# DLRM top tower: embedding lookups, pairwise products, three-layer MLP

A Trainium2 kernel in raw Bass, and a series of changes to it. Each change is traced through the code, then its result is given.

The kernel works in halves of 256 samples, each made of two tiles of 128. Small tables are staged in SBUF, split into `tab_hi` and `tab_lo` and selected by one-hot matmuls, while the other tables are gathered by indirect DMA into `emb` and transposed on the tensor engine; both paths end in `embT`. The tensor engine multiplies groups of four samples into `gram`, the scalar engine copies the result to `inter`, and the sync queue stores the diagonal blocks to the DRAM tensor `grams` and, sharing the last tile with the scalar and GpSimd queues, loads them back as `packed` rows for the MLP. The four banks of `work` rotate in the order that `take` computes, with `filled` (the one-hot selections aside) and `freed` counting their uses. Other ordering between engines also comes from semaphores, such as `onehot_ready`, `grammed`, `extracted`, `stored` and `y_stored`.

## The inputs

The reference program's inputs, by name, type and shape:

~~~text
r_bottom_mlp_out: float32 [2048, 128]
ids: int32 [2048, 27]
tbl_0: float32 [1250, 128]
tbl_1: float32 [1250, 128]
tbl_2: float32 [125000, 128]
tbl_3: float32 [1250, 128]
tbl_4: float32 [1000, 128]
tbl_5: float32 [1250, 128]
tbl_6: float32 [12500, 128]
tbl_7: float32 [1000, 128]
tbl_8: float32 [1250, 128]
tbl_9: float32 [1000, 128]
tbl_10: float32 [1250, 128]
tbl_11: float32 [1000, 128]
tbl_12: float32 [1000, 128]
tbl_13: float32 [1250, 128]
tbl_14: float32 [1250, 128]
tbl_15: float32 [1000, 128]
tbl_16: float32 [1250, 128]
tbl_17: float32 [12500, 128]
tbl_18: float32 [12500, 128]
tbl_19: float32 [12500, 128]
tbl_20: float32 [1000, 128]
tbl_21: float32 [1250, 128]
tbl_22: float32 [12500, 128]
tbl_23: float32 [1250, 128]
tbl_24: float32 [1000, 128]
tbl_25: float32 [12500, 128]
tbl_26: float32 [12500, 128]
W_top1: float32 [607, 512]
b_top1: float32 [512]
W_top2: float32 [512, 256]
b_top2: float32 [256]
W_top3: float32 [256, 1]
~~~

## The kernel

This version passes the check below.

~~~python
from contextlib import ExitStack
import concourse.bass as bass
from concourse import mybir
F32 = mybir.dt.float32
F32R = mybir.dt.float32r
I32 = mybir.dt.int32
U32 = mybir.dt.uint32
ALU = mybir.AluOpType
ACT = mybir.ActivationFunctionType
P = 128
QUADS = 4
QS = P // QUADS
HALF = 2 * P
BANK = 512
BANKS = 4
SELECTED = 10
SPAN = 8
RING = 3
TILE_SLOTS = 2
STAGE = 3
def table_chunks(rows):
    chunks = -(-rows // P)
    while rows % chunks:
        chunks += 1
    return rows // chunks, chunks
def dlrm_tower(nc, bottom, ids, sel_ids, gather_tables, select_tables, w_top1, b_top1, w_top2, b_top2, w_top3, out):
    B, D = bottom.shape
    NGA, NSEL = len(gather_tables), len(select_tables)
    NF = NGA + NSEL
    HALVES = B // HALF
    TILES = 2 * HALVES
    PAIRS = NF * (NF - 1) // 2
    H1, H2 = w_top1.shape[1], w_top2.shape[1]
    M1, M2 = H1 // P, H2 // P
    QN = HALF // QUADS
    assert D == P and w_top1.shape[0] == D + PAIRS + D and NF < QS and M1 == 4 and M2 == 2
    NG = NF - 1
    PAIR_ROWS = [min(P, PAIRS - a) for a in range(0, PAIRS, P)]
    CH = len(PAIR_ROWS)
    X_ORDER = [CH] + list(reversed(range(CH)))
    X_ROWS = PAIR_ROWS + [D]
    PACKS = []
    for f in range(1, NF):
        k, g = f * (f - 1) // 2, 0
        while g < f:
            n = min(f - g, P - k % P)
            PACKS.append((f, g, n, k // P, k % P))
            k, g = k + n, g + n
    PACKS.sort(key=lambda pack: -pack[3])
    PACKS_OF = [len([pack for pack in PACKS if pack[3] == c]) for c in range(CH)]
    POOL_PACKS_OF = [len([pack for pack in PACKS[2::3] if pack[3] == c]) for c in range(CH)]
    assert CH == 3
    NGR = -(-NGA // 4)
    GROUPS = [list(range(g * NGA // NGR, (g + 1) * NGA // NGR)) for g in range(NGR)]
    shapes = sorted({t.shape[0] for t in select_tables})
    FOURS = []
    for rows in shapes:
        of_shape = [i for i in range(NSEL) if select_tables[i].shape[0] == rows]
        FOURS += [(of_shape[a:a + 4],) + table_chunks(rows) for a in range(0, len(of_shape), 4)]
    K = FOURS[0][1]
    assert all(k == K for _, k, _ in FOURS) and all(four[-1] - four[0] == len(four) - 1 for four, _, _ in FOURS)
    CHUNKS = [table_chunks(t.shape[0])[1] for t in select_tables]
    CHUNK_AT = [sum(CHUNKS[:i]) for i in range(NSEL)]
    TABLE_ORDER = [i for four, _, _ in FOURS for i in four]
    ONEHOTS = [(j, c) for j, (_, _, chunks) in enumerate(FOURS) for c in range(chunks)]
    ROW_IDS = sorted({c for _, _, c in FOURS})
    ROW_AT = {c: sum(x for x in ROW_IDS if x < c) for c in ROW_IDS}
    NOH = len(ONEHOTS)
    GRAMS = P // QUADS // SPAN
    ROWS = QUADS * NF
    COLS = QUADS * NG
    use, fill, used, upto = {}, {}, [0] * BANKS, {}
    def take(*key):
        n = use["next"] = use.get("next", -1) + 1
        use[key] = (n % BANKS, used[n % BANKS])
        used[n % BANKS] += 1
        if key[0] != "select":
            fill[key] = len(fill) + 1
        upto[key] = list(used)
    def take_mlp(h, *layers):
        for layer in layers:
            for m in range({"mlp1": 2, "mlp2": M2, "mlp3": 1}[layer]):
                take(layer, h, m)
    for h in range(HALVES):
        for j, (four, _, _) in enumerate(FOURS):
            for b in range(-(-len(four) // 2)):
                take("select", h, j, b)
        for g in range(NGR):
            take("rows", 2 * h, g)
        if h:
            take_mlp(h - 1, "mlp1")
        take("bottom", h)
        for g in range(NGR):
            take("rows", 2 * h + 1, g)
        if h:
            take_mlp(h - 1, "mlp2", "mlp3")
    take_mlp(HALVES - 1, "mlp1", "mlp2", "mlp3")
    ids_v = ids.rearrange("(n p) f -> p n f", p=P)
    bottom_v = bottom.rearrange("(m b p) d -> m p b d", b=HALF // P, p=P)
    out_v = out.rearrange("(m s t b) one -> m t s (b one)", s=QUADS, t=2, b=QS)
    grams = nc.dram_tensor("grams", [TILES, QUADS, NF, NG, QS], F32, kind="Internal").ap()
    with ExitStack() as ctx:
        def sb(name, shape, dt=F32):
            return ctx.enter_context(nc.sbuf_tensor(name, shape, dt))
        def sem(name):
            return ctx.enter_context(nc.semaphore(name))
        ident = sb("ident", [P, P])
        row_id = sb("row_id", [P, sum(ROW_IDS)], I32)
        row_idf = sb("row_idf", [P, sum(ROW_IDS)])
        ids_all = sb("ids_all", [P, TILES, NGA], I32)
        ids_bc = sb("ids_bc", [P, NSEL, HALF], I32)
        onehot = sb("onehot", [P, RING, 4 * HALF], F32R)
        tab_hi = sb("tab_hi", [P, sum(CHUNKS), D], F32R)
        tab_lo = sb("tab_lo", [P, sum(CHUNKS), D], F32R)
        emb = sb("emb", [P, TILE_SLOTS, NGA, D])
        embT = sb("embT", [P, 2, P, NF])
        inter = sb("inter", [P, COLS, QS])
        packed = sb("packed", [P, CH, HALF])
        bot = sb("bot", [P, HALF // P, D])
        x_hi = sb("x_hi", [P, CH + 1, HALF], F32R)
        x_lo = sb("x_lo", [P, CH + 1, HALF], F32R)
        w1_hi = sb("w1_hi", [P, CH + 1, H1], F32R)
        w1_lo = sb("w1_lo", [P, CH + 1, H1], F32R)
        w2 = sb("w2", [P, M1, H2])
        w3 = sb("w3", [P, M2])
        b1 = sb("b1", [P, M1])
        b2 = sb("b2", [P, M2])
        h1 = sb("h1", [P, M1, HALF])
        h2 = sb("h2", [P, M2, HALF])
        y = sb("y", [1, HALF])
        longest, short = max(CHUNKS) * D, min(CHUNKS) * D
        whole = inter[:, :, :].rearrange("p c n -> p (c n)")
        stage = [whole[:, 0:longest], h1[:, :, :].rearrange("p m n -> p (m n)"), whole[:, longest:2 * longest]]
        assert 2 * longest <= COLS * QS and short <= M1 * HALF and all(CHUNKS[i] * D <= short for n, i in enumerate(TABLE_ORDER) if n % STAGE == 1)
        w1_raw = [h1[:, :, :].rearrange("p m n -> p (m n)").rearrange("p (c n) -> p c n", n=H1),
                  h2[:, :, :].rearrange("p (o m) n -> p o (m n)", o=1)]
        w1_bot = [packed[:, 0:2, :].rearrange("p c n -> p (c n)"), h2[:, :, :].rearrange("p m n -> p (m n)")]
        work = ctx.enter_context(nc.psum_tensor("work", [P, BANKS, BANK], F32))
        gram = ctx.enter_context(nc.psum_tensor("gram", [P, 2, SPAN, P], F32))
        ids_loaded = [sem("ids_loaded_first"), sem("ids_loaded_rest")]
        ids_bc_loaded = sem("ids_bc_loaded")
        row_id_ready = sem("row_id_ready")
        row_idf_ready = sem("row_idf_ready")
        ident_zeroed = sem("ident_zeroed")
        ident_ready = sem("ident_ready")
        table_staged = [sem(f"table_staged_{i}") for i in range(STAGE)]
        table_hi = sem("table_hi")
        table_lo = sem("table_lo")
        w1_bot_loaded = sem("w1_bot_loaded")
        w1_loaded = sem("w1_loaded")
        w1_bot_summed = sem("w1_bot_summed")
        w1_hi_ready = sem("w1_hi_ready")
        w1_split = sem("w1_split")
        weights_loaded = sem("weights_loaded")
        gathered = [[sem(f"gathered_{t}_{g}") for g in range(NGR)] for t in range(TILE_SLOTS)]
        onehot_ready = sem("onehot_ready")
        onehot_used = sem("onehot_used")
        filled = sem("filled")
        freed = [sem(f"freed_{b}") for b in range(BANKS)]
        grammed = sem("grammed")
        extracted = sem("extracted")
        stored = sem("stored")
        packs_loaded = [sem(f"packs_loaded_{c}") for c in range(CH)]
        packs_pool = [sem(f"packs_pool_{c}") for c in range(CH)]
        packed_hi_ready = sem("packed_hi_ready")
        packed_split = sem("packed_split")
        bot_loaded = sem("bot_loaded")
        bottom_hi_ready = sem("bottom_hi_ready")
        y_stored = sem("y_stored")
        block = ctx.enter_context(nc.Block())
        def bank(*key):
            return work[:, use[key][0], :]
        def is_filled(eng, *key):
            eng.wait_ge(filled, fill[key])
        def is_freed(eng, *key):
            eng.wait_ge(freed[use[key][0]], use[key][1] + 1)
        def freeing(*key):
            return freed[use[key][0]]
        def by_tile(*key):
            return bank(*key)[:, 0:HALF].rearrange("d (s t b) -> d t s b", s=QUADS, t=2)
        def load_packs(eng, t, packs, loaded):
            for f, g, n, c, k in packs:
                eng.dma_start(packed[k:k + n, c, t % 2 * P:(t % 2 + 1) * P].rearrange("k (s n) -> k s n", s=QUADS),
                              grams[t, :, f, g:g + n, :].rearrange("s k n -> k s n")).then_inc(loaded[c], 16)
        @block.sync
        def _(sp):
            sp.dma_start(ids_all[:, 0:2, :], ids_v[:, 0:2, :]).then_inc(ids_loaded[0], 16)
            for n, i in enumerate(TABLE_ORDER):
                if n >= STAGE:
                    sp.wait_ge(table_lo, n - STAGE + 1)
                k, chunks = table_chunks(select_tables[i].shape[0])
                for part in (slice(0, k // 16 * 16), slice(k // 16 * 16, k)):
                    sp.dma_start(stage[n % STAGE][part, 0:chunks * D],
                                 select_tables[i].rearrange("(p c) d -> p (c d)", c=chunks)[part, :]).then_inc(table_staged[n % STAGE], 16)
                if n == 0:
                    sp.dma_start(ids_bc[:, :, :], sel_ids[0].to_broadcast([P, NSEL, HALF])).then_inc(ids_bc_loaded, 16)
                if n == 1:
                    sp.dma_start(ids_all[:, 2:, :], ids_v[:, 2:, :]).then_inc(ids_loaded[1], 16)
            sp.dma_start(bot[:, :, :], bottom_v[0]).then_inc(bot_loaded, 16)
            sp.wait_ge(w1_split, 1)
            for c, k in enumerate(PAIR_ROWS):
                sp.dma_start(w1_raw[c // 2][0:k, c % 2, :], w_top1[D + c * P:D + c * P + k, :]).then_inc(w1_loaded, 16)
            def store(t):
                sp.wait_ge(extracted, (t + 1) * GRAMS)
                for q in range(QUADS):
                    sp.dma_start(grams[t, q, 1:NF, :, :], inter[q * NF + 1:(q + 1) * NF, q * NG:(q + 1) * NG, :]).then_inc(stored, 16)
                sp.wait_ge(stored, 16 * QUADS * (t + 1))
            for h in range(HALVES):
                if h + 1 < HALVES:
                    sp.wait_ge(onehot_ready, (h + 1) * NOH)
                    sp.dma_start(ids_bc[:, :, :], sel_ids[h + 1].to_broadcast([P, NSEL, HALF])).then_inc(ids_bc_loaded, 16)
                store(2 * h)
                if h:
                    sp.wait_ge(packed_split, CH * h)
                load_packs(sp, 2 * h, PACKS, packs_loaded)
                if h + 1 < HALVES:
                    is_filled(sp, "bottom", h)
                    sp.dma_start(bot[:, :, :], bottom_v[h + 1]).then_inc(bot_loaded, 16)
                store(2 * h + 1)
                load_packs(sp, 2 * h + 1, PACKS if h + 1 < HALVES else PACKS[0::3], packs_loaded)
            sp.wait_ge(y_stored, 16 * HALVES)
        @block.gpsimd
        def _(pool):
            for c in ROW_IDS:
                pool.iota(row_id[:, ROW_AT[c]:ROW_AT[c] + c], pattern=[[1, c]], base=0, channel_multiplier=c).then_inc(row_id_ready, 1)
            pool.wait_ge(ident_zeroed, 1)
            pool.affine_select(out=ident[:, :], in_=ident[:, :], compare_op=ALU.not_equal, fill=1.0,
                               base=0, pattern=[[-1, P]], channel_multiplier=1).then_inc(ident_ready, 1)
            pool.wait_ge(ids_loaded[0], 16)
            for t in range(TILES):
                if t == 2:
                    pool.wait_ge(ids_loaded[1], 16)
                for g, features in enumerate(GROUPS):
                    if t >= TILE_SLOTS:
                        is_filled(pool, "rows", t - TILE_SLOTS, g)
                    for f in features:
                        pool.indirect_dma_start(
                            out=emb[:, t % TILE_SLOTS, f, :], out_offset=None, in_=gather_tables[f],
                            in_offset=bass.IndirectOffsetOnAxis(ap=ids_all[:, t, f:f + 1].bitcast(U32), axis=0),
                        ).then_inc(gathered[t % TILE_SLOTS][g], 16)
            pool.wait_ge(packed_split, CH * (HALVES - 1))
            pool.wait_ge(stored, 16 * QUADS * TILES)
            load_packs(pool, TILES - 1, PACKS[2::3], packs_pool)
        @block.tensor
        def _(pe):
            def take_bank(*key):
                b, n = use[key]
                if n:
                    pe.wait_ge(freed[b], n)
                return work[:, b, :]
            def select(h, j):
                four, k, chunks = FOURS[j]
                banks = [take_bank("select", h, j, b) for b in range(-(-len(four) // 2))]
                for c in range(chunks):
                    at = h * NOH + ONEHOTS.index((j, c))
                    pe.wait_ge(onehot_ready, at + 1)
                    for i, f in enumerate(four):
                        if h == 0 and c == 0:
                            pe.wait_ge(table_lo, TABLE_ORDER.index(f) + 1)
                        out = banks[i // 2][:, i % 2 * HALF:(i % 2 + 1) * HALF]
                        for part in (tab_hi, tab_lo):
                            mm = nc.tensor.matmul(out, part[0:k, CHUNK_AT[f] + c, :], onehot[0:k, at % RING, i * HALF:(i + 1) * HALF],
                                                  start=(c == 0 and i % 2 == 0 and part is tab_hi),
                                                  stop=(c == chunks - 1 and part is tab_lo), skip_group_check=True)
                    mm.then_inc(onehot_used, 1)
            def rows(t):
                for g, features in enumerate(GROUPS):
                    pe.wait_ge(gathered[t % TILE_SLOTS][g], (t // TILE_SLOTS + 1) * 16 * len(features))
                    out = take_bank("rows", t, g)
                    for j, f in enumerate(features):
                        last = nc.tensor.transpose(out[:, j * P:(j + 1) * P], emb[:, t % TILE_SLOTS, f, :], ident[:, :])
                    last.then_inc(filled, 1)
            def products(t, us):
                for b, n in enumerate(upto["rows", t, NGR - 1]):
                    pe.wait_ge(freed[b], n)
                for u in us:
                    n = t * GRAMS + u
                    if n >= 2:
                        pe.wait_ge(extracted, n - 1)
                    for q in range(SPAN):
                        a = (u * SPAN + q) * QUADS
                        four = embT[:, t % 2, a:a + QUADS, :]
                        last = nc.tensor.matmul(gram[0:ROWS, n % 2, q, 0:COLS], four.rearrange("d s f -> d (s f)"),
                                                four[:, :, 0:NG], start=True, stop=True)
                    last.then_inc(grammed, 1)
            def bottom_rows(h):
                pe.wait_ge(bot_loaded, (h + 1) * 16)
                out = take_bank("bottom", h)
                for b in range(HALF // P):
                    last = nc.tensor.transpose(out[:, b * P:(b + 1) * P], bot[:, b, :], ident[:, :])
                last.then_inc(filled, 1)
            def mlp1(h):
                if h == 0:
                    pe.wait_ge(w1_split, 3)
                blocks = [take_bank("mlp1", h, m // 2)[:, m % 2 * HALF:(m % 2 + 1) * HALF] for m in range(M1)]
                for n, c in enumerate(X_ORDER):
                    k = X_ROWS[c]
                    if c == CH:
                        is_freed(pe, "bottom", h)
                    else:
                        pe.wait_ge(packed_split, h * CH + n)
                    for m, out in enumerate(blocks):
                        cols = slice(m * P, (m + 1) * P)
                        nc.tensor.matmul(out, w1_hi[0:k, c, cols], x_hi[0:k, c, :], start=(n == 0 and m % 2 == 0), stop=False, skip_group_check=True)
                        nc.tensor.matmul(out, w1_hi[0:k, c, cols], x_lo[0:k, c, :], start=False, stop=False, skip_group_check=True)
                        last = nc.tensor.matmul(out, w1_lo[0:k, c, cols], x_hi[0:k, c, :], start=False, stop=(n == CH), skip_group_check=True)
                        if n == CH and m % 2:
                            last.then_inc(filled, 1)
            def mlp2(h):
                if h == 0:
                    pe.wait_ge(weights_loaded, 16 * 4)
                for m in range(M2):
                    out = take_bank("mlp2", h, m)[:, 0:HALF]
                    for c in range(M1):
                        if m == 0:
                            is_freed(pe, "mlp1", h, c // 2)
                        last = nc.tensor.matmul(out, w2[:, c, m * P:(m + 1) * P], h1[:, c, :], start=(c == 0), stop=(c == M1 - 1))
                    last.then_inc(filled, 1)
            def mlp3(h):
                out = take_bank("mlp3", h, 0)[0:1, 0:HALF]
                for c in range(M2):
                    is_freed(pe, "mlp2", h, c)
                    last = nc.tensor.matmul(out, w3[:, c:c + 1], h2[:, c, :], start=(c == 0), stop=(c == M2 - 1))
                last.then_inc(filled, 1)
            pe.wait_ge(ident_ready, 1)
            for h in range(HALVES):
                for j in range(len(FOURS)):
                    select(h, j)
                rows(2 * h)
                products(2 * h, range(GRAMS))
                if h:
                    mlp1(h - 1)
                bottom_rows(h)
                rows(2 * h + 1)
                if h:
                    mlp2(h - 1)
                products(2 * h + 1, range(2))
                if h:
                    mlp3(h - 1)
                products(2 * h + 1, range(2, GRAMS))
            mlp1(HALVES - 1)
            mlp2(HALVES - 1)
            mlp3(HALVES - 1)
        def rows_out(eng, copy, t, g):
            f, k = GROUPS[g][0], len(GROUPS[g])
            is_filled(eng, "rows", t, g)
            copy(embT[:, t % 2, :, f:f + k],
                 bank("rows", t, g)[:, 0:k * P].rearrange("d (f n) -> d n f", n=P)).then_inc(freeing("rows", t, g), 1)
        @block.vector
        def _(dve):
            dve.memset(ident[:, :], 0.0).then_inc(ident_zeroed, 1)
            dve.wait_ge(row_id_ready, len(ROW_IDS))
            nc.vector.tensor_copy(row_idf[:, :], row_id[:, :]).then_inc(row_idf_ready, 1)
            dve.wait_ge(row_idf_ready, 1)
            def split_table(n):
                i = TABLE_ORDER[n]
                rows = slice(CHUNK_AT[i], CHUNK_AT[i] + CHUNKS[i])
                dve.wait_ge(table_hi, n + 1)
                nc.vector.tensor_tensor(tab_lo[0:K, rows, :].rearrange("p c d -> p (c d)"), stage[n % STAGE][0:K, 0:CHUNKS[i] * D],
                                        tab_hi[0:K, rows, :].rearrange("p c d -> p (c d)").bitcast(F32), ALU.subtract).then_inc(table_lo, 1)
            def one_hot(h, n):
                j, c = ONEHOTS[n]
                four, k, chunks = FOURS[j]
                at = h * NOH + n
                if n == 0:
                    dve.wait_ge(ids_bc_loaded, 16 * (h + 1))
                if at >= RING:
                    dve.wait_ge(onehot_used, at - RING + 1)
                nc.vector.tensor_scalar(onehot[0:k, at % RING, 0:len(four) * HALF],
                                        ids_bc[0:k, four[0]:four[-1] + 1, :].rearrange("p i n -> p (i n)"),
                                        row_idf[0:k, ROW_AT[chunks] + c:ROW_AT[chunks] + c + 1], None, ALU.is_equal).then_inc(onehot_ready, 1)
            def split_w1_bottom():
                dve.wait_ge(w1_bot_loaded, 32)
                nc.vector.tensor_tensor(w1_bot[0], w1_bot[0], w1_bot[1], ALU.add).then_inc(w1_bot_summed, 1)
                dve.wait_ge(w1_bot_summed, 1)
                nc.vector.tensor_copy(w1_hi[:, CH, :], w1_bot[0]).then_inc(w1_hi_ready, 1)
                dve.wait_ge(w1_hi_ready, 1)
                nc.vector.tensor_tensor(w1_lo[:, CH, :], w1_bot[0], w1_hi[:, CH, :].bitcast(F32), ALU.subtract).then_inc(w1_split, 1)
            def split_w1():
                dve.wait_ge(w1_loaded, 16 * CH)
                parts = [(PAIR_ROWS[1], slice(0, 2), w1_raw[0]), (PAIR_ROWS[2], slice(2, 3), w1_raw[1])]
                for k, cs, raw in parts:
                    nc.vector.tensor_copy(w1_hi[0:k, cs, :], raw[0:k, :, :]).then_inc(w1_hi_ready, 1)
                for n, (k, cs, raw) in enumerate(parts):
                    dve.wait_ge(w1_hi_ready, n + 2)
                    nc.vector.tensor_tensor(w1_lo[0:k, cs, :], raw[0:k, :, :], w1_hi[0:k, cs, :].bitcast(F32), ALU.subtract).then_inc(w1_split, 1)
            def split_packed(h):
                for n, c in enumerate(X_ORDER[1:]):
                    k = X_ROWS[c]
                    dve.wait_ge(packed_hi_ready, h * CH + n + 1)
                    nc.vector.tensor_tensor(x_lo[0:k, c, :], packed[0:k, c, :], x_hi[0:k, c, :].bitcast(F32), ALU.subtract).then_inc(packed_split, 1)
            def split_bottom(h):
                dve.wait_ge(bottom_hi_ready, h + 1)
                nc.vector.tensor_tensor(x_lo[:, CH, :].rearrange("d (t s b) -> d t s b", t=2, s=QUADS), by_tile("bottom", h),
                                        x_hi[:, CH, :].bitcast(F32).rearrange("d (t s b) -> d t s b", t=2, s=QUADS), ALU.subtract).then_inc(freeing("bottom", h), 1)
            tables = 0
            for h in range(HALVES):
                for n in range(NOH):
                    if h == 0 and ONEHOTS[n][1] == 0:
                        for _ in FOURS[ONEHOTS[n][0]][0]:
                            split_table(tables)
                            tables += 1
                    one_hot(h, n)
                for g in range(1, NGR, 2):
                    rows_out(dve, nc.vector.tensor_copy, 2 * h, g)
                if h:
                    split_packed(h - 1)
                else:
                    split_w1_bottom()
                    split_w1()
                split_bottom(h)
                for g in range(1, NGR, 2):
                    rows_out(dve, nc.vector.tensor_copy, 2 * h + 1, g)
            split_packed(HALVES - 1)
        @block.scalar
        def _(act):
            for n, i in enumerate(TABLE_ORDER):
                rows = slice(CHUNK_AT[i], CHUNK_AT[i] + CHUNKS[i])
                act.wait_ge(table_staged[n % STAGE], 32 * (n // STAGE + 1))
                nc.scalar.copy(tab_hi[0:K, rows, :].rearrange("p c d -> p (c d)"), stage[n % STAGE][0:K, 0:CHUNKS[i] * D]).then_inc(table_hi, 1)
            act.dma_start(w1_bot[0], w_top1[0:D, :]).then_inc(w1_bot_loaded, 16)
            act.dma_start(w1_bot[1], w_top1[D + PAIRS:, :]).then_inc(w1_bot_loaded, 16)
            act.dma_start(w2[:, :, :], w_top2.rearrange("(c p) n -> p c n", p=P)).then_inc(weights_loaded, 16)
            with nc.allow_non_contiguous_dma(reason="a few hundred elements"):
                act.dma_start(w3[:, :], w_top3.rearrange("(c p) one -> p (c one)", p=P)).then_inc(weights_loaded, 16)
                act.dma_start(b1[:, :], b_top1.rearrange("(c p) -> p c", p=P)).then_inc(weights_loaded, 16)
                act.dma_start(b2[:, :], b_top2.rearrange("(c p) -> p c", p=P)).then_inc(weights_loaded, 16)
            def select_out(h, j):
                four, k, chunks = FOURS[j]
                act.wait_ge(onehot_used, h * NOH + max(x for x, one in enumerate(ONEHOTS) if one[0] == j) + 1)
                for b in range(-(-len(four) // 2)):
                    two = four[2 * b:2 * b + 2]
                    f, n = NGA + two[0], len(two)
                    nc.scalar.copy(embT[:, :, :, f:f + n], bank("select", h, j, b)[:, 0:n * HALF].rearrange("d (f i p) -> d i p f", f=n, p=P)
                                   ).then_inc(freeing("select", h, j, b), 1)
            def extract(t, u):
                n = t * GRAMS + u
                act.wait_ge(grammed, n + 1)
                if t:
                    act.wait_ge(stored, 16 * QUADS * t)
                nc.scalar.copy(inter[0:ROWS, :, u * SPAN:(u + 1) * SPAN],
                               gram[0:ROWS, n % 2, :, 0:COLS].rearrange("f q g -> f g q")).then_inc(extracted, 1)
            def round_packed(h):
                if h:
                    is_filled(act, "mlp1", h - 1, 1)
                for c in X_ORDER[1:]:
                    k = X_ROWS[c]
                    by_pool = POOL_PACKS_OF[c] if h + 1 == HALVES else 0
                    act.wait_ge(packs_loaded[c], 16 * (2 * PACKS_OF[c] * (h + 1) - by_pool))
                    if by_pool:
                        act.wait_ge(packs_pool[c], 16 * by_pool)
                    nc.scalar.copy(x_hi[0:k, c, :], packed[0:k, c, :]).then_inc(packed_hi_ready, 1)
            def round_bottom(h):
                is_filled(act, "bottom", h)
                nc.scalar.copy(x_hi[:, CH, :].rearrange("d (t s b) -> d t s b", t=2, s=QUADS), by_tile("bottom", h)).then_inc(bottom_hi_ready, 1)
            def relu1(h):
                if h == 0:
                    act.wait_ge(weights_loaded, 16 * 4)
                for m in range(M1):
                    if m % 2 == 0:
                        is_filled(act, "mlp1", h, m // 2)
                    last = nc.scalar.activation(h1[:, m, :], bank("mlp1", h, m // 2)[:, m % 2 * HALF:(m % 2 + 1) * HALF], ACT.Relu, bias=b1[:, m:m + 1])
                    if m % 2:
                        last.then_inc(freeing("mlp1", h, m // 2), 1)
            def relu2(h):
                for m in range(M2):
                    is_filled(act, "mlp2", h, m)
                    nc.scalar.activation(h2[:, m, :], bank("mlp2", h, m)[:, 0:HALF], ACT.Relu, bias=b2[:, m:m + 1]).then_inc(freeing("mlp2", h, m), 1)
            def result(h):
                is_filled(act, "mlp3", h, 0)
                if h:
                    act.wait_ge(y_stored, 16 * h)
                nc.scalar.copy(y[:, :], bank("mlp3", h, 0)[0:1, 0:HALF]).then_inc(freeing("mlp3", h, 0), 1)
                is_freed(act, "mlp3", h, 0)
                act.dma_start(out_v[h], y[:, :].rearrange("o (t s b) -> o t s b", t=2, s=QUADS)).then_inc(y_stored, 16)
            for h in range(HALVES):
                if h:
                    act.wait_ge(grammed, 2 * h * GRAMS)
                for j in range(len(FOURS)):
                    select_out(h, j)
                for g in range(0, NGR, 2):
                    rows_out(act, nc.scalar.copy, 2 * h, g)
                extract(2 * h, 0)
                if h:
                    round_packed(h - 1)
                for u in range(1, GRAMS):
                    extract(2 * h, u)
                if h:
                    relu1(h - 1)
                round_bottom(h)
                for g in range(0, NGR, 2):
                    rows_out(act, nc.scalar.copy, 2 * h + 1, g)
                if h:
                    relu2(h - 1)
                for u in range(GRAMS):
                    extract(2 * h + 1, u)
                    if h and u == 1:
                        result(h - 1)
            last = HALVES - 1
            act.wait_ge(packed_split, CH * last)
            act.wait_ge(stored, 16 * QUADS * TILES)
            load_packs(act, TILES - 1, PACKS[1::3], packs_loaded)
            round_packed(last)
            relu1(last)
            relu2(last)
            result(last)
NF = 27
D = 128
def kernel(**inputs):
    import numpy as _np
    import concourse.bacc as _bacc
    from concourse import mybir as _mybir
    from concourse.bass_utils import run_bass_kernel_spmd as _run
    nc = _bacc.Bacc("TRN2", target_bir_lowering=False, num_devices=1)
    arrays = {}
    def take(name, a):
        a = _np.ascontiguousarray(a)
        arrays[f"in_{name}"] = a
        return nc.dram_tensor(f"in_{name}", a.shape, _mybir.dt.from_np(a.dtype), kind="ExternalInput").ap()
    by_rows = sorted(range(NF), key=lambda f: (inputs[f"tbl_{f}"].shape[0], f))
    selected = sorted(by_rows[:SELECTED])
    gathered = sorted(by_rows[SELECTED:])
    order = gathered + selected
    w = _np.asarray(inputs["W_top1"])
    pairs = [(max(order[f], order[g]), min(order[f], order[g])) for f in range(NF) for g in range(f)]
    at = [D + a * (a - 1) // 2 + b for a, b in pairs]
    w = _np.concatenate([w[:D], w[_np.array(at)], w[D + len(at):]])
    ids = _np.asarray(inputs["ids"])
    ids = ids.reshape(-1, QUADS, HALF // P, QS, NF).transpose(0, 2, 3, 1, 4).reshape(ids.shape)
    sel_ids = ids[:, selected].reshape(-1, HALF, SELECTED).transpose(0, 2, 1)
    sel_ids = _np.concatenate([sel_ids, _np.zeros_like(sel_ids[:1])])[:, None]
    args = [take("bottom", inputs["r_bottom_mlp_out"]), take("ids", ids[:, gathered]), take("sel_ids", sel_ids),
            [take(f"tbl_{f}", inputs[f"tbl_{f}"]) for f in gathered],
            [take(f"tbl_{f}", inputs[f"tbl_{f}"]) for f in selected], take("W_top1", w)]
    args += [take(n, inputs[n]) for n in ("b_top1", "W_top2", "b_top2", "W_top3")]
    out = nc.dram_tensor("out_0", (ids.shape[0], 1), F32, kind="ExternalOutput").ap()
    dlrm_tower(nc, *args, out)
    r = _run(nc, [arrays], core_ids=[0])
    return r.results[0]["out_0"]
~~~

## The check

Each version is built for the chip and then run in the instruction-level simulator with its race detector on. The run must end, and the outputs must be finite and agree with the reference within bounds. A version can fail by a data race (a PSUM bank conflict among them), a semaphore race, a deadlock, NaN or inf, wrong values, a read of memory that it has not written, or a refusal by the build. The simulator fills memory that was never written with NaN and refuses most reads of bytes that still belong to an earlier tile.

## Change 1, to the kernel above

This one passes the check and is taken as given; a later change starts from it.

~~~diff
--- before.py
+++ after.py
@@ -13,7 +13,7 @@
 HALF = 2 * P
 BANK = 512
 BANKS = 4
-SELECTED = 10
+SELECTED = 9
 SPAN = 8
 RING = 3
 TILE_SLOTS = 2
@@ -129,9 +129,9 @@
         h2 = sb("h2", [P, M2, HALF])
         y = sb("y", [1, HALF])
         longest, short = max(CHUNKS) * D, min(CHUNKS) * D
+        assert longest + 2 * short <= COLS * QS and all(CHUNKS[i] * D <= short for n, i in enumerate(TABLE_ORDER) if n % STAGE != 2)
         whole = inter[:, :, :].rearrange("p c n -> p (c n)")
-        stage = [whole[:, 0:longest], h1[:, :, :].rearrange("p m n -> p (m n)"), whole[:, longest:2 * longest]]
-        assert 2 * longest <= COLS * QS and short <= M1 * HALF and all(CHUNKS[i] * D <= short for n, i in enumerate(TABLE_ORDER) if n % STAGE == 1)
+        stage = [whole[:, 0:short], whole[:, short:2 * short], whole[:, 2 * short:2 * short + longest]]
         w1_raw = [h1[:, :, :].rearrange("p m n -> p (m n)").rearrange("p (c n) -> p c n", n=H1),
                   h2[:, :, :].rearrange("p (o m) n -> p o (m n)", o=1)]
         w1_bot = [packed[:, 0:2, :].rearrange("p c n -> p (c n)"), h2[:, :, :].rearrange("p m n -> p (m n)")]
@@ -205,6 +205,9 @@
                 for q in range(QUADS):
                     sp.dma_start(grams[t, q, 1:NF, :, :], inter[q * NF + 1:(q + 1) * NF, q * NG:(q + 1) * NG, :]).then_inc(stored, 16)
                 sp.wait_ge(stored, 16 * QUADS * (t + 1))
+            def store_y(h):
+                is_freed(sp, "mlp3", h, 0)
+                sp.dma_start(out_v[h], y[:, :].rearrange("o (t s b) -> o t s b", t=2, s=QUADS)).then_inc(y_stored, 16)
             for h in range(HALVES):
                 if h + 1 < HALVES:
                     sp.wait_ge(onehot_ready, (h + 1) * NOH)
@@ -216,8 +219,11 @@
                 if h + 1 < HALVES:
                     is_filled(sp, "bottom", h)
                     sp.dma_start(bot[:, :, :], bottom_v[h + 1]).then_inc(bot_loaded, 16)
+                if h:
+                    store_y(h - 1)
                 store(2 * h + 1)
                 load_packs(sp, 2 * h + 1, PACKS if h + 1 < HALVES else PACKS[0::3], packs_loaded)
+            store_y(HALVES - 1)
             sp.wait_ge(y_stored, 16 * HALVES)
         @block.gpsimd
         def _(pool):
@@ -471,8 +477,6 @@
                 if h:
                     act.wait_ge(y_stored, 16 * h)
                 nc.scalar.copy(y[:, :], bank("mlp3", h, 0)[0:1, 0:HALF]).then_inc(freeing("mlp3", h, 0), 1)
-                is_freed(act, "mlp3", h, 0)
-                act.dma_start(out_v[h], y[:, :].rearrange("o (t s b) -> o t s b", t=2, s=QUADS)).then_inc(y_stored, 16)
             for h in range(HALVES):
                 if h:
                     act.wait_ge(grammed, 2 * h * GRAMS)
~~~

## Change 2, to the kernel above

~~~diff
--- before.py
+++ after.py
@@ -67,8 +67,10 @@
     ROW_AT = {c: sum(x for x in ROW_IDS if x < c) for c in ROW_IDS}
     NOH = len(ONEHOTS)
     GRAMS = P // QUADS // SPAN
-    ROWS = QUADS * NF
-    COLS = QUADS * NG
+    TWO = QUADS // 2
+    SIDE = P // 2
+    ROWS = SIDE + TWO * NF
+    COLS = TWO * NG
     use, fill, used, upto = {}, {}, [0] * BANKS, {}
     def take(*key):
         n = use["next"] = use.get("next", -1) + 1
@@ -115,6 +117,7 @@
         emb = sb("emb", [P, TILE_SLOTS, NGA, D])
         embT = sb("embT", [P, 2, P, NF])
         inter = sb("inter", [P, COLS, QS])
+        stages = sb("stages", [P, 2 * max(CHUNKS) * D])
         packed = sb("packed", [P, CH, HALF])
         bot = sb("bot", [P, HALF // P, D])
         x_hi = sb("x_hi", [P, CH + 1, HALF], F32R)
@@ -129,14 +132,13 @@
         h2 = sb("h2", [P, M2, HALF])
         y = sb("y", [1, HALF])
         longest, short = max(CHUNKS) * D, min(CHUNKS) * D
-        whole = inter[:, :, :].rearrange("p c n -> p (c n)")
-        stage = [whole[:, 0:longest], h1[:, :, :].rearrange("p m n -> p (m n)"), whole[:, longest:2 * longest]]
-        assert 2 * longest <= COLS * QS and short <= M1 * HALF and all(CHUNKS[i] * D <= short for n, i in enumerate(TABLE_ORDER) if n % STAGE == 1)
+        stage = [stages[:, 0:longest], h1[:, :, :].rearrange("p m n -> p (m n)"), stages[:, longest:2 * longest]]
+        assert short <= M1 * HALF and all(CHUNKS[i] * D <= short for n, i in enumerate(TABLE_ORDER) if n % STAGE == 1)
         w1_raw = [h1[:, :, :].rearrange("p m n -> p (m n)").rearrange("p (c n) -> p c n", n=H1),
                   h2[:, :, :].rearrange("p (o m) n -> p o (m n)", o=1)]
         w1_bot = [packed[:, 0:2, :].rearrange("p c n -> p (c n)"), h2[:, :, :].rearrange("p m n -> p (m n)")]
         work = ctx.enter_context(nc.psum_tensor("work", [P, BANKS, BANK], F32))
-        gram = ctx.enter_context(nc.psum_tensor("gram", [P, 2, SPAN, P], F32))
+        gram = ctx.enter_context(nc.psum_tensor("gram", [P, 2, SPAN, SIDE], F32))
         ids_loaded = [sem("ids_loaded_first"), sem("ids_loaded_rest")]
         ids_bc_loaded = sem("ids_bc_loaded")
         row_id_ready = sem("row_id_ready")
@@ -203,7 +205,8 @@
             def store(t):
                 sp.wait_ge(extracted, (t + 1) * GRAMS)
                 for q in range(QUADS):
-                    sp.dma_start(grams[t, q, 1:NF, :, :], inter[q * NF + 1:(q + 1) * NF, q * NG:(q + 1) * NG, :]).then_inc(stored, 16)
+                    row, col = q // TWO * SIDE + q % TWO * NF, q % TWO * NG
+                    sp.dma_start(grams[t, q, 1:NF, :, :], inter[row + 1:row + NF, col:col + NG, :]).then_inc(stored, 16)
                 sp.wait_ge(stored, 16 * QUADS * (t + 1))
             for h in range(HALVES):
                 if h + 1 < HALVES:
@@ -279,9 +282,10 @@
                         pe.wait_ge(extracted, n - 1)
                     for q in range(SPAN):
                         a = (u * SPAN + q) * QUADS
-                        four = embT[:, t % 2, a:a + QUADS, :]
-                        last = nc.tensor.matmul(gram[0:ROWS, n % 2, q, 0:COLS], four.rearrange("d s f -> d (s f)"),
-                                                four[:, :, 0:NG], start=True, stop=True)
+                        for side in range(2):
+                            two = embT[:, t % 2, a + side * TWO:a + (side + 1) * TWO, :]
+                            last = nc.tensor.matmul(gram[side * SIDE:side * SIDE + TWO * NF, n % 2, q, 0:COLS], two.rearrange("d s f -> d (s f)"),
+                                                    two[:, :, 0:NG], start=True, stop=True)
                     last.then_inc(grammed, 1)
             def bottom_rows(h):
                 pe.wait_ge(bot_loaded, (h + 1) * 16)
~~~

Each four-sample product into `gram` becomes two two-sample products starting at partitions 0 and `SIDE`, `gram` and `COLS` shrink, and two staging slots move to the new tensor `stages`. Two things are to be checked: whether `row` and `col` in `store` name the block that `products` writes for each `q`, and whether every partition of `gram[0:ROWS]` that `extract` reads has been written.

For sample s of a group of four, `products` takes `side` s // 2 and places the block at partition side·64 + (s % 2)·27 and column (s % 2)·26. `store` computes (`row`, `col`) as (0, 0), (27, 26), (64, 0) and (91, 26) for its four `q`. These are the same four corners, so the first place holds.

`ROWS` is 64 + 2·27 = 118 and `COLS` is 52. The writers of `gram` are the matmuls: side 0 writes partitions 0–53 and side 1 writes 64–117. The Trainium skill, "PSUM — Partial Sum Buffer", states that the unnamed partitions of a written quadrant keep their data untouched, so 54–63 stay as they were at the start.

`extract(0, 0)` waits for `grammed` to reach 1 and copies `gram[0:ROWS, n % 2, :, 0:COLS]`, ten never-written partitions included. On a chip those stale rows would reach only `inter[54:64]`, outside the rows 1–26, 28–53, 65–90 and 92–117 that `store` reads. The simulator's rule is broken at this first copy.

Verdict: it reads memory that it has not written, or goes out of bounds.

Result: the version read memory that it had not written, or went out of bounds.

~~~text
RuntimeError: Attempt to read data for psum tensor gram (id: 2) accessed memory that's partially uninitialized
~~~

## Change 3, to the kernel above

~~~diff
--- before.py
+++ after.py
@@ -67,8 +67,10 @@
     ROW_AT = {c: sum(x for x in ROW_IDS if x < c) for c in ROW_IDS}
     NOH = len(ONEHOTS)
     GRAMS = P // QUADS // SPAN
-    ROWS = QUADS * NF
-    COLS = QUADS * NG
+    TWO = QUADS // 2
+    SIDE = P // 2
+    ROWS = SIDE + TWO * NF
+    COLS = TWO * NG
     use, fill, used, upto = {}, {}, [0] * BANKS, {}
     def take(*key):
         n = use["next"] = use.get("next", -1) + 1
@@ -115,6 +117,7 @@
         emb = sb("emb", [P, TILE_SLOTS, NGA, D])
         embT = sb("embT", [P, 2, P, NF])
         inter = sb("inter", [P, COLS, QS])
+        stages = sb("stages", [P, 2 * max(CHUNKS) * D])
         packed = sb("packed", [P, CH, HALF])
         bot = sb("bot", [P, HALF // P, D])
         x_hi = sb("x_hi", [P, CH + 1, HALF], F32R)
@@ -129,20 +132,20 @@
         h2 = sb("h2", [P, M2, HALF])
         y = sb("y", [1, HALF])
         longest, short = max(CHUNKS) * D, min(CHUNKS) * D
-        whole = inter[:, :, :].rearrange("p c n -> p (c n)")
-        stage = [whole[:, 0:longest], h1[:, :, :].rearrange("p m n -> p (m n)"), whole[:, longest:2 * longest]]
-        assert 2 * longest <= COLS * QS and short <= M1 * HALF and all(CHUNKS[i] * D <= short for n, i in enumerate(TABLE_ORDER) if n % STAGE == 1)
+        stage = [stages[:, 0:longest], h1[:, :, :].rearrange("p m n -> p (m n)"), stages[:, longest:2 * longest]]
+        assert short <= M1 * HALF and all(CHUNKS[i] * D <= short for n, i in enumerate(TABLE_ORDER) if n % STAGE == 1)
         w1_raw = [h1[:, :, :].rearrange("p m n -> p (m n)").rearrange("p (c n) -> p c n", n=H1),
                   h2[:, :, :].rearrange("p (o m) n -> p o (m n)", o=1)]
         w1_bot = [packed[:, 0:2, :].rearrange("p c n -> p (c n)"), h2[:, :, :].rearrange("p m n -> p (m n)")]
         work = ctx.enter_context(nc.psum_tensor("work", [P, BANKS, BANK], F32))
-        gram = ctx.enter_context(nc.psum_tensor("gram", [P, 2, SPAN, P], F32))
+        gram = ctx.enter_context(nc.psum_tensor("gram", [P, 2, SPAN, SIDE], F32))
         ids_loaded = [sem("ids_loaded_first"), sem("ids_loaded_rest")]
         ids_bc_loaded = sem("ids_bc_loaded")
         row_id_ready = sem("row_id_ready")
         row_idf_ready = sem("row_idf_ready")
         ident_zeroed = sem("ident_zeroed")
         ident_ready = sem("ident_ready")
+        gram_zeroed = sem("gram_zeroed")
         table_staged = [sem(f"table_staged_{i}") for i in range(STAGE)]
         table_hi = sem("table_hi")
         table_lo = sem("table_lo")
@@ -203,7 +206,8 @@
             def store(t):
                 sp.wait_ge(extracted, (t + 1) * GRAMS)
                 for q in range(QUADS):
-                    sp.dma_start(grams[t, q, 1:NF, :, :], inter[q * NF + 1:(q + 1) * NF, q * NG:(q + 1) * NG, :]).then_inc(stored, 16)
+                    row, col = q // TWO * SIDE + q % TWO * NF, q % TWO * NG
+                    sp.dma_start(grams[t, q, 1:NF, :, :], inter[row + 1:row + NF, col:col + NG, :]).then_inc(stored, 16)
                 sp.wait_ge(stored, 16 * QUADS * (t + 1))
             for h in range(HALVES):
                 if h + 1 < HALVES:
@@ -275,13 +279,16 @@
                     pe.wait_ge(freed[b], n)
                 for u in us:
                     n = t * GRAMS + u
+                    if n == 0:
+                        pe.wait_ge(gram_zeroed, 1)
                     if n >= 2:
                         pe.wait_ge(extracted, n - 1)
                     for q in range(SPAN):
                         a = (u * SPAN + q) * QUADS
-                        four = embT[:, t % 2, a:a + QUADS, :]
-                        last = nc.tensor.matmul(gram[0:ROWS, n % 2, q, 0:COLS], four.rearrange("d s f -> d (s f)"),
-                                                four[:, :, 0:NG], start=True, stop=True)
+                        for side in range(2):
+                            two = embT[:, t % 2, a + side * TWO:a + (side + 1) * TWO, :]
+                            last = nc.tensor.matmul(gram[side * SIDE:side * SIDE + TWO * NF, n % 2, q, 0:COLS], two.rearrange("d s f -> d (s f)"),
+                                                    two[:, :, 0:NG], start=True, stop=True)
                     last.then_inc(grammed, 1)
             def bottom_rows(h):
                 pe.wait_ge(bot_loaded, (h + 1) * 16)
@@ -349,6 +356,7 @@
         @block.vector
         def _(dve):
             dve.memset(ident[:, :], 0.0).then_inc(ident_zeroed, 1)
+            dve.memset(gram[P // QUADS:SIDE, :, :, :], 0.0).then_inc(gram_zeroed, 1)
             dve.wait_ge(row_id_ready, len(ROW_IDS))
             nc.vector.tensor_copy(row_idf[:, :], row_id[:, :]).then_inc(row_idf_ready, 1)
             dve.wait_ge(row_idf_ready, 1)
~~~

Each four-sample product becomes two two-sample products at partitions 0 and `SIDE` of a narrower `gram`, staging moves to `stages`, and the vector engine zeroes part of `gram` under `gram_zeroed`. Two things are to be checked: whether the memset and the matmuls together write everything `extract` reads in `gram[0:ROWS]`, and whether `gram_zeroed` orders the memset before the first matmul on the partitions they share.

`ROWS` is 64 + 54 = 118 and `COLS` is 52. For each of the eight `q` in slot `n % 2`, side 0 writes partitions 0–53 and side 1 writes 64–117, columns 0–51. `dve.memset(gram[P // QUADS:SIDE, :, :, :], 0.0)` writes partitions 32–63 in both slots. Together they cover 0–117, all that `extract` reads. The zeros of 54–63 go to `inter[54:64]`, which lies outside the rows 1–26, 28–53, 65–90 and 92–117 that `store` takes.

The shared partitions are 32–53. The memset is the second vector instruction and stands in front of that queue's first wait, so its completion brings `gram_zeroed` to 1 without help from another engine. The tensor engine waits for 1 at n = 0, ahead of its first matmul into `gram`; matmuls start and complete in program order, so every later one follows too. Its earlier writes go to `work`, in other banks. With `start=True` each product overwrites the zeros. `extract(0, 0)` needs `grammed` at 1, which the last of those 16 matmuls gives.

Verdict: it passes the check.

Result: the version passed the check.

## Change 4, on top of change 3

~~~diff
--- before.py
+++ after.py
@@ -279,8 +279,6 @@
                     pe.wait_ge(freed[b], n)
                 for u in us:
                     n = t * GRAMS + u
-                    if n == 0:
-                        pe.wait_ge(gram_zeroed, 1)
                     if n >= 2:
                         pe.wait_ge(extracted, n - 1)
                     for q in range(SPAN):
~~~

The tensor engine's wait on `gram_zeroed` before its first product is removed, while the memset of `gram` and its increment stay. Two things are to be checked: whether the remaining waits of `products` and `select` order that memset before the first matmul into `gram`, and whether `extract` reads the partitions no matmul writes only after the memset has ended.

The memset of `gram` is second on the vector queue. Behind it come the copy into `row_idf`, `dve.wait_ge(row_idf_ready, 1)`, the subtractions for the tables of `FOURS[0]`, and then `one_hot(0, 0)`, whose completion raises `onehot_ready` to 1. That queue is strict FIFO, and the Trainium skill, "VectorE: DVE Perf Modes", reports that a semaphore or one intervening vector operation removes a stale read of an earlier vector write. Several operations, and the wait for the copy that follows the memset, stand here.

`select(0, 0)` waits for `onehot_ready` at 1, and on the tensor engine it precedes `rows(0)` and `products(0, range(GRAMS))`. The latter also waits on `freed` for every bank in `upto["rows", 0, NGR - 1]`; groups 1 and 3 of those five are freed by vector copies further down the same queue. The first matmul on partitions 32–53 therefore follows the memset.

Partitions 54–63 hold only the memset's zeros. `extract(0, 0)` waits for `grammed` at 1, raised by the last of 16 matmuls that stand behind those same waits, so the zeros are written before they are read. `gram_zeroed` reaches 1 and holds nobody up.

Verdict: it passes the check.

Result: the version passed the check.

## Change 5, on top of change 3

~~~diff
--- before.py
+++ after.py
@@ -138,7 +138,7 @@
                   h2[:, :, :].rearrange("p (o m) n -> p o (m n)", o=1)]
         w1_bot = [packed[:, 0:2, :].rearrange("p c n -> p (c n)"), h2[:, :, :].rearrange("p m n -> p (m n)")]
         work = ctx.enter_context(nc.psum_tensor("work", [P, BANKS, BANK], F32))
-        gram = ctx.enter_context(nc.psum_tensor("gram", [P, 2, SPAN, SIDE], F32))
+        gram = ctx.enter_context(nc.psum_tensor("gram", [P, 2, SPAN, P], F32))
         ids_loaded = [sem("ids_loaded_first"), sem("ids_loaded_rest")]
         ids_bc_loaded = sem("ids_bc_loaded")
         row_id_ready = sem("row_id_ready")
~~~

The last dimension of `gram` grows from `SIDE` to `P`, while the products, the memset and `extract` keep their index expressions. Two things are to be checked: whether `work` and the larger `gram` fit in PSUM with each matmul output inside one bank, and whether the memset and the matmuls still write all that `extract` reads from `gram[0:ROWS, n % 2, :, 0:COLS]`.

`work` takes 4·512·4 = 8192 bytes per partition, four banks. `gram` grows from 4096 to 2·8·128·4 = 8192 bytes, another four. The sum is 16384 bytes, exactly the eight banks of a partition. One `q` now spans 512 bytes, so four of them fill a bank, and an output of `COLS` = 52 floats, 208 bytes from the start of its `q`, ends inside that bank. A slot `n % 2` is two whole banks, so the tensor engine filling one slot shares no bank with `extract` reading the other. Reuse of a slot still waits for `extracted` at n − 1, the copy of product n − 2.

`extract` reads partitions 0–117 and columns 0–51 of all eight `q`. Side 0 writes partitions 0–53 and side 1 writes 64–117 in those columns. The memset names its last three dimensions in full, so it covers partitions 32–63 over all 128 columns of both slots, which supplies 54–63; the wait on `gram_zeroed` at n = 0 puts it first. Columns 52–127 lie beyond the read, so every element read has been written.

Verdict: it passes the check.

Result: the version passed the check.

## Change 6, on top of change 1

~~~diff
--- before.py
+++ after.py
@@ -129,9 +129,9 @@
         h2 = sb("h2", [P, M2, HALF])
         y = sb("y", [1, HALF])
         longest, short = max(CHUNKS) * D, min(CHUNKS) * D
-        assert longest + 2 * short <= COLS * QS and all(CHUNKS[i] * D <= short for n, i in enumerate(TABLE_ORDER) if n % STAGE != 2)
         whole = inter[:, :, :].rearrange("p c n -> p (c n)")
-        stage = [whole[:, 0:short], whole[:, short:2 * short], whole[:, 2 * short:2 * short + longest]]
+        stage = [whole[:, 0:longest], h1[:, :, :].rearrange("p m n -> p (m n)"), whole[:, longest:2 * longest]]
+        assert 2 * longest <= COLS * QS and short <= M1 * HALF and all(CHUNKS[i] * D <= short for n, i in enumerate(TABLE_ORDER) if n % STAGE == 1)
         w1_raw = [h1[:, :, :].rearrange("p m n -> p (m n)").rearrange("p (c n) -> p c n", n=H1),
                   h2[:, :, :].rearrange("p (o m) n -> p o (m n)", o=1)]
         w1_bot = [packed[:, 0:2, :].rearrange("p c n -> p (c n)"), h2[:, :, :].rearrange("p m n -> p (m n)")]
~~~

The staging slots return to two slices of `inter` of length `longest` plus `h1`, with the earlier assertion, while nine selected tables and `store_y` stay. Two things are to be checked: whether the nine tables in `TABLE_ORDER` satisfy the size assertions for `inter` and `h1`, and whether the last read of a table staged in `h1` precedes the load of `w1_raw` there.

`selected` comes from `by_rows[:SELECTED]`, so the nine tables are nine of the ten that the original kernel asserts on, the smallest ones. Their `longest` is no greater and `short` is the same, so `2 * longest <= COLS * QS`, 3328 floats, and `short <= M1 * HALF`, 1024 floats, carry over. The version it starts from bounds every position with `n % STAGE != 2` by `short`, which includes positions 1, 4 and 7, the ones staged in `h1`. The two slices of `inter` meet at `longest` and do not overlap.

The last table in `h1` is n = 7. Its readers are the scalar copy that raises `table_hi` and `split_table(7)`, which waits for `table_hi` at 8. On the vector queue `split_table(8)`, the remaining one-hots and `split_w1_bottom` come after it, and the last of these raises `w1_split` to 1 behind its own waits on `w1_bot_summed` and `w1_hi_ready`. The sync queue passes `sp.wait_ge(w1_split, 1)` before it loads `w1_raw`, so both reads of `h1` have ended by then.

Verdict: it passes the check.

Result: the version passed the check.
